# Two-layer decoder with self-attention, cumulative mean, cross-attention and mixture-of-experts

A Trainium2 kernel in raw Bass, and a series of changes to it. Each change is traced through the code, then its result is given.

The kernel streams token groups through two interleaved streams, in a head part, a `Fori` body over `passes - 1` trips and a tail part, and the four compute engines each walk the same list of steps. PE does matmuls and transposes into PSUM; ScalarE does exponentials and many copies out of PSUM; VectorE does the softmax arithmetic, normalisation and routing; GpSimd adds biases and prepares gates; the sync queue loads and stores. The small steps share four PSUM banks, `light`, numbered by a running use count `u`, and use `u` lives in bank `u % LIGHT`. PE's `take(u)` waits until all earlier uses of that bank are drained (`light_done`), a reader waits for `light_full`, and PE's `read_out` waits until a given use has been copied out. Ordering between engines is by explicit semaphores; inside the parts most thresholds are computed from the step's position, the part and the loop trip.

## The inputs

The reference program's inputs, by name, type and shape:

~~~text
x: float32 [64, 64, 128]
ctx_512: float32 [64, 64, 64]
itok_BxS2xS_0_7: int32 [64, 64, 64]
L0_attn_W_attn: float32 [128, 384]
L0_attn_b_attn: float32 [384]
L0_attn_W_proj: float32 [128, 128]
L0_attn_b_proj: float32 [128]
L0_xattn_proj_in: float32 [8, 256, 128]
L0_xattn_proj_out: float32 [8, 128, 256]
L0_ffn_W_gate: float32 [128, 8]
L0_ffn_b_gate: float32 [8]
L0_ffn_W1: float32 [8, 128, 128]
L0_ffn_b1: float32 [8, 128]
L0_ffn_W2: float32 [8, 128, 128]
L0_ffn_b2: float32 [8, 128]
L1_xattn_Wq: float32 [128, 128]
L1_xattn_bq: float32 [128]
L1_xattn_Wk: float32 [64, 128]
L1_xattn_bk: float32 [128]
L1_xattn_Wv: float32 [64, 128]
L1_xattn_bv: float32 [128]
L1_ffn_W_router: float32 [128, 8]
L1_ffn_b_router: float32 [8]
L1_ffn_W1: float32 [8, 128, 512]
L1_ffn_b1: float32 [8, 512]
L1_ffn_W2: float32 [8, 512, 128]
L1_ffn_b2: float32 [8, 128]
~~~

## The kernel

This version passes the check below. Parts that the changes do not touch are left out, as marked.

~~~python
from contextlib import ExitStack
import concourse.bass as bass
from concourse import mybir
F32 = mybir.dt.float32
F32R = mybir.dt.float32r
BF16 = mybir.dt.bfloat16
I32 = mybir.dt.int32
U32 = mybir.dt.uint32
ALU = mybir.AluOpType
ACT = mybir.ActivationFunctionType
AX = mybir.AxisListType
P = 128
D = 128
S = 64
TILES = 4
G = TILES * P
SEQS = G // S
STREAMS = 2
H = 16
HD = D // H
PAIRS = H // 2
E = 8
CD = 64
VW = 4 * HD + 2
LIGHT = 4
EPS = 1e-5
LNS = 6
CHUNKS = {2: 2, 3: 1, 6: 4}
ATT_SCALE = float(HD) ** -0.5
CLEARED = 1 + 2 * STREAMS
CONSTS_IN = 32
ATT_PACK = [("ident", P, P), ("parity", P, 2), ("pair_mask", P, PAIRS), ("vmask", P, D), ("outmask", P, 2),
            ("mean_w", P, P), ("iota", P, E), ("eps", P, 1), ("w_attn", P, 3 * D),
            ("b_attn", P, 3), ("w_proj", P, D), ("b_proj", 1, D), ("w_xk", CD, D), ("b_xk", P, 1), ("w_xv", CD, D)]
FFN_PACK = [("w_xq", P, D), ("b_xq", P, 1), ("b_xv", P, D)] + [
    x for st in (3, 6) for x in ((f"b_in{st}", P, E * CHUNKS[st]), (f"b_out{st}", E, D),
                                 (f"w_gate{st}", P, E), (f"b_gate{st}", P, E))]
MASK_PACK = [("identb", P, P), ("causal", P, PAIRS * S)]
def width(columns):
    return sum(n for _, _, n in columns)
PIECE = 512
PIECES = sum(CHUNKS.values()) * E * P // PIECE
SPLIT_EARLY = (CHUNKS[2] + CHUNKS[3]) * E * P // PIECE
def piece_at(k):
    a = k * PIECE
    for st, n in CHUNKS.items():
        if a < n * E * P:
            return st, a
        a -= n * E * P
SPLIT = (0, 1, 4)
WHOLE = (1, 3, 4)
EXP_LN_SET = "natural_log_exp_and_others"
def norm(s, n):
    turn = [("ln_turn", s, n)] if n in SPLIT + WHOLE else []
    return [("ln_stats", s, n), ("ln_scale", s, n)] + turn + ([("ln_split", s, n)] if n in SPLIT else [])
# ... lines 56 to 70 left out
def experts(s, stage):
    out = [("up", s, stage, 0)]
    for e in range(E):
        if e + 1 < E:
            out.append(("up", s, stage, e + 1))
        out.append(("down", s, stage, e))
    return out
def router(s, stage):
    return [("router", s, stage), ("gateT", s, stage), ("biases", s, stage)]
def middle(s):
    return ([("cummean", s)] + norm(s, 3) + [("x_q", s), ("x_scores", s), ("x_turn", s), ("x_values", s)]
            + norm(s, 4) + router(s, 6))
def weave(heavy, light):
    out, done = [], 0
    for n, step in enumerate(heavy):
        out.append(step)
        upto = len(light) * (n + 1) // len(heavy)
        out += light[done:upto]
        done = upto
    return out
# ... lines 91 to 109 left out
LIGHT_USES = {"att_in": 1, "att_qk": 2, "att_v": 2, "ctx_in": 2, "ctx_kv": 2, "att_scores": 1, "att_turn": 1,
              "att_values": 1, "att_join": 1, "att_out": 1, "ln_turn": 1, "router": 1, "gateT": 1, "biases": 1,
              "cummean": 1, "x_q": 1, "x_scores": 1, "x_turn": 1, "x_values": 2}
LINKS = {"att_scores": 1, "att_values": 2, "ln_stats": 2, "ln_scale": 3, ("router", 3): 5, ("router", 6): 8,
         "x_scores": 1, "x_values": 2}
def counts(step):
    kind = step[0]
    return {"light": LIGHT_USES.get(kind, 0), "link": LINKS.get(kind, LINKS.get((kind, step[-1]), 0)),
            "chunk": CHUNKS[step[2]] if kind == "up" else 0, "expert": kind == "down"}
class Part:
    def __init__(self, steps, before, passes):
        self.steps, self.before, self.each, self.passes = steps, dict(before), {}, passes
        run = {k: 0 for k in before}
        for step, _ in steps:
            self.each[step] = dict(run)
            for k, n in counts(step).items():
                run[k] += n
        self.total = run
    def at(self, it):
        return Place(self, it)
class Place:
    def __init__(self, part, it):
        self.part, self.it = part, it
        self.looped = not isinstance(it, int)
    def first(self, what, step):
        return self.part.each[step][what]
    def count(self, what, n, ring=1):
        whole = (self.part.before[what] + n) // ring
        return self.it * (self.part.total[what] // ring) + whole if self.looped else whole
    def nth(self, ahead, per, more):
        return self.it * per + (ahead * per + more)
def decoder(nc, t):
# ... lines 142 to 148 left out
    with ExitStack() as ctx:
        def sb(name, shape, dt=F32):
            return ctx.enter_context(nc.sbuf_tensor(name, shape, dt))
        def sem(name):
            return ctx.enter_context(nc.semaphore(name))
        def sems(name, n):
            return [sem(f"{name}{i}") for i in range(n)]
        def cut(tile, columns):
            out, at = {}, 0
            for name, rows, n in columns:
                out[name] = tile[0:rows, at:at + n]
                at += n
            return out
# ... lines 162 to 178 left out
        def each(name, shape, dt=F32):
            return [sb(f"{name}{s}", shape, dt) for s in range(STREAMS)]
# ... lines 181 to 221 left out
        top_at = sb("top_at", [P, TILES, 8], U32)
        top_atf = sb("top_atf", [P, TILES, 2])
        top_w = sb("top_w", [P, TILES, 2])
        gap = sb("gap", [P, TILES])
        gap_exp = sb("gap_exp", [P, TILES])
        exp_1 = sb("exp_1", [P, TILES])
        idle = sb("idle", [P, 1])
        idle_pool = sb("idle_pool", [P, 1])
        hit = sb("hit", [P, TILES, 2, E])
        gateT = ctxT[0:E].rearrange("p (t q) -> p t q", t=TILES)
        xqT = heads[:, 0:SEQS // 2].rearrange("p b d -> p (b d)")
        max2 = sb("max2", [P, TILES])
        shifted2 = q_m[:, 0:2].rearrange("p b a q -> p (b a) q")
        probs2T = heads[:, SEQS // 2:SEQS]
        inv2 = sb("inv2", [P, TILES])
        light = ctx.enter_context(nc.psum_tensor("light", [P, LIGHT, 512], F32))
        hid = ctx.enter_context(nc.psum_tensor("hid", [P, 2, 512], F32))
        mix = ctx.enter_context(nc.psum_tensor("mix", [P, 2, 512], F32))
# ... lines 240 to 283 left out
        def piece(parts, k):
            st, a = piece_at(k)
            return parts[st][:].rearrange("p e h -> p (e h)")[:, a:a + PIECE]
        block = ctx.enter_context(nc.Block())
        @block.sync
        def _(sp):
            def load(s, group):
                sp.dma_start(xin[s][:], x_tiles[:, bass.ds(group, 1)].rearrange("p g t d -> p (g t) d")).then_inc(x_in[s], 16)
                sp.dma_start(ctx_l[s][:], ctx_tiles[:, bass.ds(group, 1)].rearrange("p g t c -> p (g t) c")).then_inc(ctx_in[s], 16)
                sp.dma_start(ctx_k[s][:], ctx_seqs[:, bass.ds(group, 1)].rearrange("p g b c -> p (g b) c")).then_inc(ctx_in[s], 16)
                sp.dma_start(tok_i[s][:], tok_seqs[:, bass.ds(group, 1)].rearrange("p g b c -> p (g b) c")).then_inc(ctx_in[s], 16)
            def store(s, group):
                sp.dma_start(out_tiles[:, bass.ds(group, 1)].rearrange("p g t d -> p (g t) d"), x[s][:]).then_inc(x_out[s], 16)
            for s in range(STREAMS):
                sp.sem_inc(x_stored[s], 1)
            for s in range(STREAMS):
                load(s, s)
            for k in range(PIECES):
                if k >= 2:
                    sp.wait_ge(w_lo_done, k - 1)
                st, a = piece_at(k)
                sp.dma_start(w_raw[:, k % 2], t[f"w_in{st}"].rearrange("p e h -> p (e h)")[:, a:a + PIECE]
                             ).then_inc(w_raw_in[k % 2], 16)
            with sp.Fori(0, passes - 1) as it:
                for s in range(STREAMS):
                    sp.wait_ge(x_done[s], it * LNS + 1)
                    sp.wait_ge(x_done[s], 1)
                    load(s, it * STREAMS + (STREAMS + s))
                for s in range(STREAMS):
                    sp.wait_ge(x_done[s], it * LNS + LNS)
                    sp.wait_ge(x_done[s], LNS)
                    store(s, it * STREAMS + s)
                    sp.wait_ge(x_out[s], it * 16 + 16)
                    sp.sem_inc(x_stored[s], 1)
            for s in range(STREAMS):
                sp.wait_ge(x_done[s], passes * LNS)
                store(s, (passes - 1) * STREAMS + s)
            for s in range(STREAMS):
                sp.wait_ge(x_out[s], 16 * passes)
        @block.gpsimd
        def _(pool):
            pool.memset(v_x[:], 0.0).then_inc(cleared, 1)
            for s in range(STREAMS):
                pool.memset(xv[s][:], 1.0).then_inc(cleared, 1)
                pool.memset(probs2[s][:], 0.0).then_inc(cleared, 1)
            pool.wait_ge(cleared, CLEARED)
            for pl in range(2):
                rows = slice(S * pl, S * pl + S)
                pool.memset(v_x[rows, :, :, 4 * HD + pl], 1.0).then_inc(ones_set, 1)
                pool.wait_ge(ones_set, pl + 1)
            pool.wait_ge(consts_in, CONSTS_IN)
            def run(at):
                def read_out(step, more=0):
                    u = at.first("light", step) + more
                    pool.wait_ge(light_done[u % LIGHT], at.count("light", u, LIGHT) + 1)
                def full(step):
                    u = at.first("light", step)
                    pool.wait_ge(light_full[u % LIGHT], at.count("light", u, LIGHT) + 1)
                for step, ahead in at.part.steps:
                    kind, s = step[:2]
                    if kind == "att_in":
                        full(step)
                        pool.wait_ge(bias_done, 1)
                        pool.tensor_tensor(xin[s][:], xin[s][:],
                                           att_bias[:].unsqueeze(1).to_broadcast([P, TILES, D]),
                                           ALU.add).then_inc(biased[s], 1)
                    elif kind == "ctx_in":
                        read_out(step)
                        pool.tensor_tensor(idle_pool[:], eps, eps, ALU.mult)
                        for e in range(E):
                            pool.tensor_scalar(picked[:, e], gate_src[:, 1], float(e), None,
                                               ALU.is_equal).then_inc(is_e_done, 1)
                            pool.wait_ge(is_e_done, at.nth(ahead, E * STREAMS, s * E + e + 1))
                            pool.tensor_tensor(picked[:, e], picked[:, e], gate_src[:, 0],
                                               ALU.mult).then_inc(picked_done, 1)
                    elif kind == "ln_turn" and step[2] == 3:
                        full(step)
                        pool.tensor_tensor(x[s][:], x[s][:], b_xv.unsqueeze(1).to_broadcast([P, TILES, D]),
                                           ALU.add).then_inc(biased[s], 1)
            run(head.at(0))
            with pool.Fori(0, passes - 1) as it:
                run(body.at(it))
            run(tail.at(passes - 1))
        @block.scalar
        def _(act):
            act.preload_act_table_set(EXP_LN_SET)
            act.dma_start(att_pack[:], t["att_pack"]).then_inc(consts_in, 16)
            act.dma_start(mask_pack[:], t["mask_pack"]).then_inc(consts_in, 16)
            for st in CHUNKS:
                if st == 3:
                    act.dma_start(ffn_pack[:], t["ffn_pack"]).then_inc(small_in, 16)
                act.dma_start(w_out[st][:], t[f"w_out{st}"]).then_inc(w_out_in[st], 16)
            act.wait_ge(consts_in, CONSTS_IN)
            for par in range(2):
                act.activation(bq_masked[:, par:par + 1], b_attn[:, 0:1], ACT.Identity,
                               scale=parity[:, par:par + 1]).then_inc(act_set_up, 1)
            act.wait_ge(act_set_up, 2)
            act.wait_ge(cleared, CLEARED)
            act.wait_ge(bias_full, 1)
            act.activation(att_bias[:], hid[:, 1, 0:D], ACT.Copy).then_inc(bias_done, 1)
            act.wait_ge(bias_done, 1)
            def run(at):
                def full(u):
                    act.wait_ge(light_full[u % LIGHT], at.count("light", u, LIGHT) + 1)
                def read_out(u):
                    act.wait_ge(light_done[u % LIGHT], at.count("light", u, LIGHT) + 1)
                def bank(u):
                    return light[:, u % LIGHT]
                for step, ahead in at.part.steps:
# ... lines 393 to 396 left out
                    if kind == "w_split":
                        k = step[2]
                        act.wait_ge(w_raw_in[k % 2], 16 * (k // 2) + 16)
                        act.activation(piece(w_hi, k), w_raw[:, k % 2], ACT.Copy).then_inc(w_hi_done, 1)
                    if kind == "att_in":
                        full(u)
                        act.activation(xT[s][:], bank(u), ACT.Copy)
                        for a in range(2):
                            ins = act.activation(x_twice[:, :, a], seqs(bank(u)), ACT.Copy)
                        ins.then_inc(light_done[u % LIGHT], 1)
                    elif kind == "att_qk":
                        full(u)
                        act.wait_ge(scores_read, at.nth(ahead, STREAMS * SEQS, s * SEQS))
                        for par in range(2):
                            ins = act.activation(q_m[:, :, par], seqs(bank(u)), ACT.Identity,
                                                 bias=bq_masked[:, par:par + 1], scale=parity[:, par:par + 1])
                        ins.then_inc(light_done[u % LIGHT], 1)
                        full(u + 1)
                        act.wait_ge(k_x_done, at.nth(ahead, STREAMS * SEQS // 2, s * SEQS // 2))
                        act.activation(kT[:], seqs(bank(u + 1)), ACT.Identity,
                                       bias=b_attn[:, 1:2]).then_inc(light_done[(u + 1) % LIGHT], 1)
                    elif kind == "ctx_in":
                        full(u + 1)
# ... lines 420 to 470 left out
                    elif kind == "gateT":
                        full(u)
                        act.activation(gateT, tiles(bank(u)[0:E]), ACT.Copy).then_inc(light_done[u % LIGHT], 1)
                    elif kind == "x_q":
                        full(u)
                        act.activation(xqT, bank(u), ACT.Identity, bias=b_xq[:, 0:1]).then_inc(light_done[u % LIGHT], 1)
                    elif kind == "x_scores":
                        read_out(u)
# ... lines 479 to 482 left out
                    elif kind == "x_turn":
                        full(u)
                        act.activation(probs2T, tiles(bank(u)), ACT.Copy).then_inc(light_done[u % LIGHT], 1)
            act.wait_ge(small_in, 16)
            run(head.at(0))
# ... lines 488 to 492 left out
        def _(dve):
            dve.wait_ge(consts_in, CONSTS_IN)
            dve.wait_ge(cleared, CLEARED)
            dve.wait_ge(ones_set, 2)
            dve.wait_ge(small_in, 16)
            def run(at):
                linked = [0, 0]
                def link(ins):
                    ins.then_inc(dve_step, 1)
                    dve.wait_ge(dve_step, at.count("link", linked[0]) + 1)
                    linked[0] += 1
                def full(u):
                    dve.wait_ge(light_full[u % LIGHT], at.count("light", u, LIGHT) + 1)
                    return light[:, u % LIGHT]
                def link_bank(u, ins):
                    ins.then_inc(light_done[u % LIGHT], 1)
                    dve.wait_ge(light_done[u % LIGHT], at.count("light", u, LIGHT) + 1)
                def carry_wait():
                    dve.memset(idle[:], 0.0)
                tiles = lambda a: a.rearrange("p (t c) -> p t c", t=TILES)
                flat = lambda a: a.rearrange("p t d -> p (t d)")
                for step, ahead in at.part.steps:
                    kind, s = step[:2]
                    u = at.first("light", step)
                    assert linked[0] == at.first("link", step), step
# ... lines 518 to 522 left out
                    elif kind == "att_keys":
                        n = step[2]
                        if n == 0:
                            u = at.first("light", ("att_qk", s)) + 1
                            dve.wait_ge(light_done[u % LIGHT], at.count("light", u, LIGHT) + 1)
                        dve.wait_ge(scores_read, at.nth(ahead, STREAMS * SEQS, s * SEQS + max(0, 2 * n - 2)))
                        for j in range(PAIRS):
                            ins = dve.tensor_scalar(k_x[:, n % 2, :, j, :], kT[:, 2 * n:2 * n + 2], pair_mask[:, j:j + 1],
                                                    None, ALU.mult)
                        ins.then_inc(k_x_done, 1)
                    elif kind == "att_v":
                        for half in range(2):
                            v = full(u + half)
                            for i in range(4):
                                ins = dve.tensor_tensor(v_x[:, 4 * half + i, :, 0:4 * HD],
                                                        tiles(v[:, i * D:(i + 1) * D]), tiles(vmask), ALU.mult)
                            ins.then_inc(light_done[(u + half) % LIGHT], 1)
                    elif kind == "ctx_in":
                        dve.wait_ge(ctx_in[s], at.nth(ahead, 48, 48))
                        dve.tensor_copy(tok_f[s], tok_i[s][:]).then_inc(tok_done, 1)
                        dve.tensor_copy(gate_src[:].rearrange("p a c -> p (a c)"),
                                        full(u)).then_inc(light_done[u % LIGHT], 1)
                    elif kind == "gates":
                        dve.wait_ge(picked_done, at.nth(ahead, E * STREAMS, (s + 1) * E))
                        dve.tensor_reduce(gate2[s][:].rearrange("p t e -> p e t"),
                                          picked[:].rearrange("p e (t k) -> p e t k", t=TILES), AX.X,
                                          ALU.add).then_inc(gate2_done, 1)
                        dve.wait_ge(gate2_done, at.nth(ahead, STREAMS, s + 1))
                    elif kind == "att_scores":
                        r = step[2] % 2
                        n = (s * SEQS + step[2]) // 2
                        sc = full(u).rearrange("p (a k) -> p a k", a=PAIRS)
                        link(dve.tensor_reduce(row_max[:, r], sc, AX.X, ALU.max))
                        dve.wait_ge(exp_done[r], at.nth(ahead, SEQS * STREAMS // 2, n))
                        dve.tensor_tensor(shifted[:, r], sc,
                                          row_max[:, r].unsqueeze(2).to_broadcast([P, PAIRS, S]),
                                          ALU.subtract).then_inc(light_done[u % LIGHT], 1)
                    elif kind == "att_values":
                        o = tiles(full(u)[:, 0:TILES * VW])
# ... lines 562 to 565 left out
                        dve.tensor_tensor(heads[:, step[2]].rearrange("p (t c d) -> p t c d", t=TILES, d=HD),
                                          o[:, :, 0:4 * HD].rearrange("p t (c d) -> p t c d", d=HD),
                                          inv_mask[:].rearrange("p (t a) b -> p t (a b)", t=TILES).unsqueeze(3)
                                          .to_broadcast([P, TILES, 4, HD]),
                                          ALU.mult).then_inc(light_done[u % LIGHT], 1)
                    elif kind == "att_out":
                        dve.wait_ge(biased[s], at.nth(ahead, 2, 1))
                        y = full(u)
                        link_bank(u, dve.tensor_tensor(flat(z[s][:]), y, flat(xin[s][:]), ALU.add))
                    elif kind == "cummean":
                        y = full(u)
                        link_bank(u, dve.tensor_tensor(flat(z[s][:]), y, flat(x[s][:]), ALU.add))
                    elif kind == "ln_stats":
                        for i in range(TILES):
                            ins = dve.bn_stats(stats[s][:, i], z[s][:, i])
                        link(ins)
                        carry_wait()
                        for i in range(TILES):
                            ins = dve.bn_aggr(meanvar[s][:, i], stats[s][:, i])
                        ins.then_inc(var_done[s], 1)
                        dve.wait_ge(var_done[s], at.nth(ahead, LNS, step[2] + 1))
                        link(dve.tensor_scalar(var_eps[s][:], meanvar[s][:, :, 1], EPS, None, ALU.add))
                    elif kind == "ln_scale":
                        dve.wait_ge(rough_done[s], at.nth(ahead, LNS, step[2] + 1))
                        link(dve.scalar_tensor_tensor(out=newton[s][:, 0], in0=rough[s][:], scalar=-0.5, in1=rough[s][:],
                                                      op0=ALU.mult, op1=ALU.mult))
# ... lines 592 to 594 left out
                        if step[2] == 0:
                            dve.wait_ge(x_stored[s], at.nth(ahead, 1, 1))
                        for i in range(TILES):
                            ins = dve.tensor_scalar(x[s][:, i], z[s][:, i], meanvar[s][:, i, 0:1], rstd[s][:, i:i + 1],
                                                    ALU.subtract, ALU.mult)
                        ins.then_inc(x_done[s], 1)
                        dve.wait_ge(x_done[s], at.nth(ahead, LNS, step[2] + 1))
                    elif kind == "ln_split":
                        u = at.first("light", ("ln_turn", s, step[2]))
                        dve.wait_ge(x_hi_done[s], at.nth(ahead, len(SPLIT), SPLIT.index(step[2]) + 1))
                        dve.tensor_tensor(x_lo[s][:], full(u), x_hi[s][:].bitcast(F32),
                                          ALU.subtract).then_inc(light_done[u % LIGHT], 1)
                    elif kind == "down":
                        stage, e = step[2:]
                        m = at.first("expert", step)
                        dve.wait_ge(mix_full[m % 2], at.count("expert", m, 2) + 1)
                        if e > 0:
                            dve.wait_ge(mix_done[(m - 1) % 2], at.count("expert", m - 1, 2) + 1)
                        g = gate2[s] if stage == 2 else gate[s]
                        so_far = x[s] if stage == 2 and e == 0 else z[s]
# ... lines 615 to 619 left out
                        if e == E - 1:
                            dve.wait_ge(mix_done[m % 2], at.count("expert", m, 2) + 1)
                    elif kind == "router":
                        stage = step[2]
                        link_bank(u, dve.tensor_tensor(logits[:], tiles(full(u)[:, 0:TILES * E]),
                                                       b_gate[stage].unsqueeze(1).to_broadcast([P, TILES, E]), ALU.add))
                        carry_wait()
                        for i in range(TILES):
                            ins = dve.max(top[:, i], logits[:, i])
                        link(ins)
                        carry_wait()
                        for i in range(TILES):
                            ins = dve.max_index(top_at[:, i], top[:, i], logits[:, i])
                        link(ins)
                        link(dve.tensor_copy(top_atf[:], top_at[:, :, 0:2]))
                        weights = top[:, :, 0:2]
                        if stage == 6:
                            dve.tensor_tensor(gap[:], top[:, :, 1], top[:, :, 0], ALU.subtract).then_inc(gap_done, 1)
                            dve.wait_ge(gap_exp_done, at.nth(ahead, STREAMS, s + 1))
                            link(dve.tensor_scalar(exp_1[:], gap_exp[:], 1.0, None, ALU.add))
                            link(dve.reciprocal(top_w[:, :, 0], exp_1[:]))
# ... lines 641 to 650 left out
                    elif kind == "x_scores":
                        sc = tiles(full(u)[:, 0:TILES * S])
                        link(dve.tensor_reduce(max2[:], sc, AX.X, ALU.max))
                        dve.tensor_tensor(shifted2, sc, max2[:].unsqueeze(2).to_broadcast([P, TILES, S]),
                                          ALU.subtract).then_inc(light_done[u % LIGHT], 1)
                    elif kind == "x_values":
                        dve.wait_ge(biased[s], at.nth(ahead, 2, 2))
                        for half in range(2):
                            o = full(u + half)[:, 0:2 * (D + 2)].rearrange("p (t c) -> p t c", t=2)
# ... lines 660 to 671 left out
        def _(pe):
            pe.wait_ge(consts_in, CONSTS_IN)
            pe.matmul(hid[:, 1, 0:D], b_attn[:, 2:3].to_broadcast([P, P]), w_proj, start=True, stop=False)
            pe.matmul(hid[:, 1, 0:D], outmask[0:1, 0:1].to_broadcast([1, P]), b_proj, start=False, stop=True).then_inc(bias_full, 1)
            pe.wait_ge(bias_done, 1)
            pe.wait_ge(cleared, CLEARED)
            pe.wait_ge(ones_set, 2)
            pe.wait_ge(act_set_up, 2)
            def run(at):
                taken = [-1]
                def take(u):
                    pe.wait_ge(light_done[u % LIGHT], at.count("light", u, LIGHT))
                    taken[0] = u
                    return light[:, u % LIGHT]
                def read_out(step, more=0):
                    u = at.first("light", step) + more
                    if u + LIGHT > taken[0]:
                        pe.wait_ge(light_done[u % LIGHT], at.count("light", u, LIGHT) + 1)
                for step, ahead in at.part.steps:
                    kind, s = step[:2]
                    u = at.first("light", step)
                    b = step[2] if len(step) > 2 else None
                    if kind == "att_in":
                        bank = take(u)
                        pe.wait_ge(x_in[s], at.nth(ahead, 16, 16))
                        for i in range(TILES):
                            ins = pe.transpose(bank[:, i * P:(i + 1) * P], xin[s][:, i], ident)
                        ins.then_inc(light_full[u % LIGHT], 1)
                    elif kind == "att_qk":
                        for j in range(2):
                            bank = take(u + j)
                            read_out(("att_in", s))
                            pe.matmul(bank, w_attn[:, j * D:(j + 1) * D], xT[s][:], start=True,
                                      stop=True).then_inc(light_full[(u + j) % LIGHT], 1)
                    elif kind == "att_v":
                        for half in range(2):
                            bank = take(u + half)
                            for i in range(4):
                                ins = pe.matmul(bank[:, i * D:(i + 1) * D],
                                                x_twice[:, 4 * half + i].rearrange("p a q -> p (a q)"),
                                                w_attn[:, 2 * D:3 * D], start=True, stop=True)
                            ins.then_inc(light_full[(u + half) % LIGHT], 1)
                    elif kind == "ctx_in":
                        bank = take(u)
                        pe.wait_ge(ctx_in[s], at.nth(ahead, 48, 48))
                        pe.wait_ge(tok_done, at.nth(ahead, STREAMS, s + 1))
                        take(u + 1)
                        pe.matmul(bank[:, 0:2], identb, identb[:, 0:2], start=True, stop=True)
                        for j, src in enumerate((ctx_k[s], tok_f[s])):
                            for i in range(TILES):
                                ins = pe.transpose(bank[:, j * TILES * S + i * S:j * TILES * S + (i + 1) * S],
                                                   src[:, 2 * i:2 * i + 2].rearrange("p b c -> p (b c)"),
                                                   ident[0:CD, 0:CD])
                        ins.then_inc(light_full[u % LIGHT], 1)
                        bank = light[:, (u + 1) % LIGHT]
                        for i in range(TILES):
                            ins = pe.transpose(bank[0:CD, i * P:(i + 1) * P], ctx_l[s][:, i], ident)
                        ins.then_inc(light_full[(u + 1) % LIGHT], 1)
                    elif kind == "ctx_kv":
                        bank = take(u)
                        read_out(("ctx_in", s), 1)
                        pe.matmul(bank, w_xk, ctxT[:], start=True, stop=True).then_inc(light_full[u % LIGHT], 1)
                        bank = take(u + 1)
                        for i in range(TILES):
                            ins = pe.matmul(bank[:, i * D:(i + 1) * D], ctxT[:, i * P:(i + 1) * P], w_xv,
                                            start=True, stop=True)
                        ins.then_inc(light_full[(u + 1) % LIGHT], 1)
                    elif kind == "att_scores":
                        bank = take(u)
                        if b == 0:
                            read_out(("att_qk", s))
                        if b % 2 == 0:
                            pe.wait_ge(k_x_done, at.nth(ahead, STREAMS * SEQS // 2, s * SEQS // 2 + b // 2 + 1))
                        pe.matmul(bank, q_m[:, b].rearrange("p a q -> p (a q)"), k_x[:, b // 2 % 2, b % 2].rearrange("p a k -> p (a k)"),
                                  start=True, stop=False).then_inc(scores_read, 1)
                        pe.matmul(bank, identb, causal, start=False, stop=True).then_inc(light_full[u % LIGHT], 1)
                    elif kind == "att_turn":
                        bank = take(u)
                        pe.wait_ge(exp_done[b % 2], at.nth(ahead, SEQS * STREAMS // 2, (s * SEQS + b) // 2 + 1))
                        for i in range(TILES):
                            ins = pe.transpose(bank[:, i * P:(i + 1) * P], probs[:, b % 2, i * P:(i + 1) * P], ident)
                        ins.then_inc(light_full[u % LIGHT], 1)
                    elif kind == "att_values":
                        bank = take(u)
                        if b == 0:
                            for half in range(2):
                                read_out(("att_v", s), half)
                        read_out(("att_turn", s, b))
                        for i in range(TILES):
                            ins = pe.matmul(bank[:, i * VW:(i + 1) * VW], probsT[:, b % 2, i], v_x[:, b, i],
                                            start=True, stop=True)
                        ins.then_inc(light_full[u % LIGHT], 1)
                    elif kind == "att_join":
                        bank = take(u)
# ... lines 766 to 779 left out
                    elif kind == "ln_turn":
                        bank = take(u)
                        pe.wait_ge(x_done[s], at.nth(ahead, LNS, b + 1))
                        for i in range(TILES):
                            ins = pe.transpose(bank[:, i * P:(i + 1) * P], x[s][:, i], ident)
                        ins.then_inc(light_full[u % LIGHT], 1)
                    elif kind == "up":
# ... lines 787 to 791 left out
                        for c in range(CHUNKS[stage]):
                            n = at.first("chunk", step) + c
                            cols = slice(c * P, (c + 1) * P)
                            pe.wait_ge(hid_done[n % 2], at.count("chunk", n, 2))
                            pe.matmul(hid[:, n % 2], w_hi[stage][:, e, cols], x_lo[s][:], start=True, stop=False)
                            pe.matmul(hid[:, n % 2], w_hi[stage][:, e, cols], x_hi[s][:], start=False, stop=False)
# ... lines 798 to 823 left out
                    elif kind == "gateT":
                        bank = take(u)
                        pe.wait_ge(gate_done[s], at.nth(ahead, 2, {3: 1, 6: 2}[b]))
                        for i in range(TILES):
                            ins = pe.transpose(bank[0:E, i * P:(i + 1) * P], gate[s][:, i], ident)
# ... lines 829 to 835 left out
                    elif kind == "cummean":
                        bank = take(u)
                        pe.wait_ge(x_done[s], at.nth(ahead, LNS, 3))
                        pe.matmul(bank, mean_w, x[s][:].rearrange("p t d -> p (t d)"), start=True,
                                  stop=True).then_inc(light_full[u % LIGHT], 1)
                    elif kind == "x_q":
                        bank = take(u)
                        read_out(("ln_turn", s, 3))
                        pe.matmul(bank, w_xq, xT[s][:], start=True, stop=True).then_inc(light_full[u % LIGHT], 1)
                    elif kind == "x_scores":
                        bank = take(u)
# ... lines 847 to 854 left out
                    elif kind == "x_turn":
                        bank = take(u)
                        pe.wait_ge(probs2_done, at.nth(ahead, 2 * STREAMS, 2 * (s + 1)))
                        for i in range(TILES):
                            ins = pe.transpose(bank[:, i * P:(i + 1) * P], probs2[s][:, i], ident)
                        ins.then_inc(light_full[u % LIGHT], 1)
                    elif kind == "x_values":
                        for half in range(2):
                            bank = take(u + half)
                            if half == 0:
                                read_out(("x_turn", s))
                                read_out(("ctx_kv", s), 1)
                            for i in range(2):
                                n = 2 * half + i
                                ins = pe.matmul(bank[:, i * (D + 2):(i + 1) * (D + 2)], probs2T[:, n], xv[s][:, n],
                                                start=True, stop=True)
                            ins.then_inc(light_full[(u + half) % LIGHT], 1)
            run(head.at(0))
            with pe.Fori(0, passes - 1) as it:
                run(body.at(it))
            run(tail.at(passes - 1))
def constants():
    import ml_dtypes
    import numpy as np
    p = np.arange(P)
    head = p // HD
    k = np.arange(S)
    causal = np.where(k[None, :] > (p % S)[:, None], -1e30, 0.0)
    row, col = p[:, None], p[None, :]
    same_seq = (row // S) == (col // S)
    f = lambda a: np.ascontiguousarray(a, np.float32)
    return {
        "ident": f(np.eye(P)), "identb": np.eye(P).astype(ml_dtypes.bfloat16),
        "causal": np.tile(causal, (1, PAIRS)).astype(ml_dtypes.bfloat16),
        "parity": f((head % 2)[:, None] == np.arange(2)), "pair_mask": f((head // 2)[:, None] == np.arange(PAIRS)),
        "vmask": f((head // 2 % 2)[None, :] == (p // S)[:, None]), "outmask": f((p // S)[:, None] == np.arange(2)),
        "mean_w": f(np.where(same_seq & (row <= col), 1.0 / (col % S + 1), 0.0)),
        "iota": f(np.tile(np.arange(E), (P, 1))), "eps": f(np.full((P, 1), EPS)),
    }
def layouts(i):
    import numpy as np
    c = np.ascontiguousarray
    def second(w):
        return c(w.reshape(E, -1, P, D).transpose(2, 0, 1, 3))
    return {
# ... lines 900 to 905 left out
        "w_gate3": i["L0_ffn_W_gate"], "b_gate3": c(np.tile(i["L0_ffn_b_gate"], (P, 1))),
        "w_xq": i["L1_xattn_Wq"], "b_xq": i["L1_xattn_bq"].reshape(D, 1), "w_xk": i["L1_xattn_Wk"],
        "b_xk": i["L1_xattn_bk"].reshape(D, 1), "w_xv": i["L1_xattn_Wv"], "b_xv": c(np.tile(i["L1_xattn_bv"], (P, 1))),
        "w_in6": c(i["L1_ffn_W1"].transpose(1, 0, 2)), "w_out6": second(i["L1_ffn_W2"]),
        "b_in6": c(i["L1_ffn_b1"].reshape(E, CHUNKS[6], P).transpose(2, 0, 1).reshape(P, -1)), "b_out6": i["L1_ffn_b2"],
        "w_gate6": i["L1_ffn_W_router"], "b_gate6": c(np.tile(i["L1_ffn_b_router"], (P, 1))),
    }
def pack(columns):
    import numpy as np
    out = np.zeros((P, sum(n for _, n in columns)), columns[0][0].dtype)
    at = 0
    for a, n in columns:
        out[:a.shape[0], at:at + n] = a
        at += n
    return out
def kernel(**inputs):
# ... lines 922 to 930 left out
    handles = {k: nc.dram_tensor(f"in_{k}", a.shape, _mybir.dt.from_np(a.dtype), kind="ExternalInput").ap()
               for k, a in arrays.items()}
    handles["out"] = nc.dram_tensor("out_dram", arrays["x"].shape, _mybir.dt.float32, kind="ExternalOutput").ap()
# ... lines 934 to 937 left out
~~~

## The check

Each version is built for the chip and then run in the instruction-level simulator with its race detector on. The run must end, and the outputs must be finite and agree with the reference within bounds. A version can fail by a data race (a PSUM bank conflict among them), a semaphore race, a deadlock, NaN or inf, wrong values, a read of memory that it has not written, or a refusal by the build. The simulator fills memory that was never written with NaN and refuses most reads of bytes that still belong to an earlier tile.

## Change 1, to the kernel above

~~~diff
--- before.py
+++ after.py
@@ -737,9 +737,9 @@
                                             start=True, stop=True)
                         ins.then_inc(light_full[(u + 1) % LIGHT], 1)
                     elif kind == "att_scores":
-                        bank = take(u)
                         if b == 0:
                             read_out(("att_qk", s))
+                        bank = take(u)
                         if b % 2 == 0:
                             pe.wait_ge(k_x_done, at.nth(ahead, STREAMS * SEQS // 2, s * SEQS // 2 + b // 2 + 1))
                         pe.matmul(bank, q_m[:, b].rearrange("p a q -> p (a q)"), k_x[:, b // 2 % 2, b % 2].rearrange("p a k -> p (a k)"),
@@ -752,7 +752,6 @@
                             ins = pe.transpose(bank[:, i * P:(i + 1) * P], probs[:, b % 2, i * P:(i + 1) * P], ident)
                         ins.then_inc(light_full[u % LIGHT], 1)
                     elif kind == "att_values":
-                        bank = take(u)
                         if b == 0:
                             for half in range(2):
                                 read_out(("att_v", s), half)
~~~

The change moves `take(u)` after `read_out(("att_qk", s))` in PE's `att_scores` step and deletes `bank = take(u)` from its `att_values` step. Two things are to be checked: whether `read_out` still orders the writes of `q_m` before the `att_scores` matmuls, and whether `bank` in `att_values` is `light[:, u % LIGHT]` for that step's own `u`, already drained by its last reader.

ScalarE's `att_qk` branch writes `q_m` with two activations, and the second carries the `light_done` increment. `read_out(("att_qk", s))` waits for that count unless `u + LIGHT > taken[0]` is false. Ahead of `take(u)` the recorded value is smaller, so the test holds at least as often. The move itself keeps `q_m` ordered.

In `att_values` no line assigns `bank` any more, so it keeps the tile of the light step ahead, use `u - 1`. The step list is among the lines left out, but the two halves of `probsT`, picked by `b % 2`, suggest that the turn of `b` + 1 stands ahead of the values of `b`. Let that turn be use `u - 1`. PE raises its `light_full`, and its reader begins copying its bank into `probsT`. The waits left in `att_values` name `att_v`, for `b` = 0, and the turn of `b` itself; neither covers that copy. PE's four matmuls write columns 0 to 135 of that bank, unordered against the copy's read. The Trainium skill's PSUM page calls this a collision, without arbitration.

A second fault follows: VectorE's `full(u)` reads bank `u % LIGHT`, which these matmuls never wrote. It is met later, since VectorE waits for the fourth matmul.

Verdict: it fails with a data race.

Result: the version failed with a data race.

~~~text
PsumBankConflict: PSUM bank conflict (core 0): Activation READ(light) and the earlier PE WRITE(light) both use PSUM bank 1, partitions 0-31, and nothing orders them: the earlier instruction is PE instruction #52 and engine Activation is only synchronized with PE instructions through #48. Two engines may not access one 2048-byte PSUM bank within the same 32-partition quadrant at the same time, reads included and whether or not their bytes overlap (here partitions 0-127 on PE and 0-127 on Activation): the bank is one single-ported RAM per partition and the hardware does not arbitrate. On trn2 the NEFF runs to completion and NRT reports TRAINIUM_NC_ERROR_TYPE_PSUM_COLLISION (NRT_EXEC_COMPLETED_WITH_ERR, code 1004), a colliding read can return corrupted data and a colliding Activation or DVE write is mostly dropped; measured for every pairing of a PE write, an Activation read or write and a DVE read or write in one block, clean across quadrants and across banks. Order the two with a semaphore wait, or put them on different banks. (neuron-cc's scheduler fences such pairs, in a pass concourse does not run; Tile serializes the accesses to each PSUM bank.)
[cut]
~~~

## Change 2, to the kernel above

This one passes the check and is taken as given; a later change starts from it.

~~~diff
--- before.py
+++ after.py
@@ -29,6 +29,7 @@
 ATT_SCALE = float(HD) ** -0.5
 CLEARED = 1 + 2 * STREAMS
 CONSTS_IN = 32
+ACT_SET_UP = 3
 ATT_PACK = [("ident", P, P), ("parity", P, 2), ("pair_mask", P, PAIRS), ("vmask", P, D), ("outmask", P, 2),
             ("mean_w", P, P), ("iota", P, E), ("eps", P, 1), ("w_attn", P, 3 * D),
             ("b_attn", P, 3), ("w_proj", P, D), ("b_proj", 1, D), ("w_xk", CD, D), ("b_xk", P, 1), ("w_xv", CD, D)]
@@ -225,6 +226,7 @@
         gap = sb("gap", [P, TILES])
         gap_exp = sb("gap_exp", [P, TILES])
         exp_1 = sb("exp_1", [P, TILES])
+        mask_f32 = picked[:].rearrange("p e c -> p (e c)")[:, 0:width(MASK_PACK)]
         idle = sb("idle", [P, 1])
         idle_pool = sb("idle_pool", [P, 1])
         hit = sb("hit", [P, TILES, 2, E])
@@ -368,7 +370,7 @@
         def _(act):
             act.preload_act_table_set(EXP_LN_SET)
             act.dma_start(att_pack[:], t["att_pack"]).then_inc(consts_in, 16)
-            act.dma_start(mask_pack[:], t["mask_pack"]).then_inc(consts_in, 16)
+            act.dma_start(mask_f32, t["mask_pack"]).then_inc(consts_in, 16)
             for st in CHUNKS:
                 if st == 3:
                     act.dma_start(ffn_pack[:], t["ffn_pack"]).then_inc(small_in, 16)
@@ -377,7 +379,8 @@
             for par in range(2):
                 act.activation(bq_masked[:, par:par + 1], b_attn[:, 0:1], ACT.Identity,
                                scale=parity[:, par:par + 1]).then_inc(act_set_up, 1)
-            act.wait_ge(act_set_up, 2)
+            act.activation(mask_pack[:], mask_f32, ACT.Copy).then_inc(act_set_up, 1)
+            act.wait_ge(act_set_up, ACT_SET_UP)
             act.wait_ge(cleared, CLEARED)
             act.wait_ge(bias_full, 1)
             act.activation(att_bias[:], hid[:, 1, 0:D], ACT.Copy).then_inc(bias_done, 1)
@@ -676,7 +679,7 @@
             pe.wait_ge(bias_done, 1)
             pe.wait_ge(cleared, CLEARED)
             pe.wait_ge(ones_set, 2)
-            pe.wait_ge(act_set_up, 2)
+            pe.wait_ge(act_set_up, ACT_SET_UP)
             def run(at):
                 taken = [-1]
                 def take(u):
@@ -685,8 +688,7 @@
                     return light[:, u % LIGHT]
                 def read_out(step, more=0):
                     u = at.first("light", step) + more
-                    if u + LIGHT > taken[0]:
-                        pe.wait_ge(light_done[u % LIGHT], at.count("light", u, LIGHT) + 1)
+                    pe.wait_ge(light_done[u % LIGHT], at.count("light", u, LIGHT) + 1)
                 for step, ahead in at.part.steps:
                     kind, s = step[:2]
                     u = at.first("light", step)
@@ -715,8 +717,7 @@
                         bank = take(u)
                         pe.wait_ge(ctx_in[s], at.nth(ahead, 48, 48))
                         pe.wait_ge(tok_done, at.nth(ahead, STREAMS, s + 1))
-                        take(u + 1)
-                        pe.matmul(bank[:, 0:2], identb, identb[:, 0:2], start=True, stop=True)
+                        pe.wait_ge(ones_set, 2)
                         for j, src in enumerate((ctx_k[s], tok_f[s])):
                             for i in range(TILES):
                                 ins = pe.transpose(bank[:, j * TILES * S + i * S:j * TILES * S + (i + 1) * S],
@@ -874,7 +875,6 @@
                 run(body.at(it))
             run(tail.at(passes - 1))
 def constants():
-    import ml_dtypes
     import numpy as np
     p = np.arange(P)
     head = p // HD
@@ -884,8 +884,7 @@
     same_seq = (row // S) == (col // S)
     f = lambda a: np.ascontiguousarray(a, np.float32)
     return {
-        "ident": f(np.eye(P)), "identb": np.eye(P).astype(ml_dtypes.bfloat16),
-        "causal": np.tile(causal, (1, PAIRS)).astype(ml_dtypes.bfloat16),
+        "ident": f(np.eye(P)), "identb": f(np.eye(P)), "causal": f(np.tile(causal, (1, PAIRS))),
         "parity": f((head % 2)[:, None] == np.arange(2)), "pair_mask": f((head // 2)[:, None] == np.arange(PAIRS)),
         "vmask": f((head // 2 % 2)[None, :] == (p // S)[:, None]), "outmask": f((p // S)[:, None] == np.arange(2)),
         "mean_w": f(np.where(same_seq & (row <= col), 1.0 / (col % S + 1), 0.0)),
~~~

## Change 3, to the kernel above

~~~diff
--- before.py
+++ after.py
@@ -623,7 +623,6 @@
                         stage = step[2]
                         link_bank(u, dve.tensor_tensor(logits[:], tiles(full(u)[:, 0:TILES * E]),
                                                        b_gate[stage].unsqueeze(1).to_broadcast([P, TILES, E]), ALU.add))
-                        carry_wait()
                         for i in range(TILES):
                             ins = dve.max(top[:, i], logits[:, i])
                         link(ins)
~~~

The change deletes the `carry_wait()` memset that stood between the `logits` addition and the `dve.max` calls in VectorE's `router` step. Two things are to be checked: whether the wait inside `link_bank` alone makes all of `logits` visible to the first `dve.max`, and whether every earlier reader of `top` is finished before `dve.max` writes it again.

One VectorE `tensor_tensor` writes all of `logits`, 4 tiles of 8 values per partition. `link_bank` attaches `light_done[u % LIGHT]` to that instruction and then makes VectorE wait for `at.count("light", u, LIGHT) + 1`. The earlier uses of the bank account for `count` increments, and PE cannot refill the bank before this one, so only the addition's completion can supply the last. The four `dve.max` calls stand behind that wait. The Trainium skill's VectorE page says the pipeline drain does not make a same-engine read after a write safe, and that a semaphore does; the semaphore is here without the memset.

The printed readers of `top` are `dve.max_index`, whose last call is waited for by `link(ins)`, and, for stage 6, the `gap` subtraction. `weights` names part of `top` as well, and its uses are among the lines left out. Any VectorE reader stands ahead of the next `logits` addition in VectorE's in-order queue, and that addition's completion is waited for before `dve.max` writes. A reader on another engine would be ordered by waits that the change leaves in place.

The deleted memset wrote only `idle` and carried no `then_inc`. No other engine could be ordered through it, so its removal takes no edge away.

Verdict: it passes the check.

Result: the version passed the check.

## Change 4, on top of change 2

~~~diff
--- before.py
+++ after.py
@@ -688,7 +688,8 @@
                     return light[:, u % LIGHT]
                 def read_out(step, more=0):
                     u = at.first("light", step) + more
-                    pe.wait_ge(light_done[u % LIGHT], at.count("light", u, LIGHT) + 1)
+                    if u + LIGHT > taken[0]:
+                        pe.wait_ge(light_done[u % LIGHT], at.count("light", u, LIGHT) + 1)
                 for step, ahead in at.part.steps:
                     kind, s = step[:2]
                     u = at.first("light", step)
@@ -717,7 +718,8 @@
                         bank = take(u)
                         pe.wait_ge(ctx_in[s], at.nth(ahead, 48, 48))
                         pe.wait_ge(tok_done, at.nth(ahead, STREAMS, s + 1))
-                        pe.wait_ge(ones_set, 2)
+                        take(u + 1)
+                        pe.matmul(bank[:, 0:2], identb, identb[:, 0:2], start=True, stop=True)
                         for j, src in enumerate((ctx_k[s], tok_f[s])):
                             for i in range(TILES):
                                 ins = pe.transpose(bank[:, j * TILES * S + i * S:j * TILES * S + (i + 1) * S],
~~~

The change makes `read_out` conditional on `taken[0]` again and restores `take(u + 1)` and the small `identb` matmul in PE's `ctx_in` step. Two things are to be checked: whether each wait that `read_out` skips is implied by an earlier `take` of the same bank, and whether `take(u + 1)` can be satisfied before PE has filled the first `ctx_in` bank.

`take(u)` waits for `light_done[u % LIGHT]` to reach `at.count("light", u, LIGHT)` and records `u`. `read_out` skips its wait only when `taken[0]` is at least `u + 4`. Because `count` divides by 4, `take(u + 4)` waited on the same semaphore for `count(u) + 1`, exactly the skipped value. `taken` restarts at -1 in each `run`, so the record belongs to the same part. The rule needs takes without gaps: `ctx_in` has 2 light uses, and the restored `take(u + 1)` records the second.

That take counts earlier uses of its bank only, the last being use `u - 3`. PE raised that use's `light_full` in an earlier step. The step list is left out, but the kernel above, which passes, makes the same take at the same point of the same list, so that use's reader does not wait for this step. Bank `u % LIGHT` is a different bank, so its transposes are not needed.

The small matmul reads `identb`, cast before `act_set_up` reaches 3, which PE awaited ahead of `run`. It writes columns 0 and 1 of a bank already taken. The first transpose overwrites columns 0 to 63, and PE's matmuls complete in program order. The deleted wait on `ones_set` repeats one that PE passes ahead of `run`.

Verdict: it passes the check.

Result: the version passed the check.
